# A change to a kernel

A Trainium2 kernel in raw Bass. Each change is traced through the code before it is run; then its result is given, and at the end why.

## The inputs

The reference program's inputs, by name, type and shape:

~~~text
x: float32 [4, 512, 512]
ctx_512: float32 [4, 512, 128]
mask_SxS2_bk1: bool [512, 512]
mask_BxS2_bf0: bool [4, 512]
L0_xattn_Wq: float32 [128, 128]
L0_xattn_bq: float32 [128]
L0_xattn_Wk: float32 [128, 128]
L0_xattn_bk: float32 [128]
L0_ffn_router_w: float32 [512, 8]
L0_ffn_gate_up_w: float32 [8, 512, 512]
L0_ffn_down_w: float32 [8, 256, 512]
L0_ffn_shared_gate_w: float32 [512, 256]
L0_ffn_shared_up_w: float32 [512, 256]
L0_ffn_shared_down_w: float32 [256, 512]
~~~

## The kernel

This version passes the check below. Parts that the changes do not touch are left out, as marked.

~~~python
import numpy as np
import concourse.bass as bass
from concourse import mybir
from contextlib import ExitStack
P = 128
B, S, D, H = 4, 512, 512, 128
T = B * S
TILES = T // P
RT = S // P
KC = D // P
E, K, I = 8, 2, 256
IC = I // P
SHARED = 0
LATE = E // 2 + 2
CH = 2
ROUTED = (K * T + E * (P - 1)) // P
JOBS = TILES + ROUTED
EPS = 1e-5
SCALING = float(H) ** -0.5
BIG = 3e38
MASKED = -1e30
LAG = 2
HEAD = RT + LAG
LOOP_END = B - 1
SCRATCH = 2048
SLOTS = 4
def build(nc, x, ctx, mask, kpad, wq, bq, wk, bk, router_w, gate_up_w, down_w, sg_w, su_w, sd_w, out):
    f32r = mybir.dt.float32r
    f32, bf16, i32, u8 = mybir.dt.float32, mybir.dt.bfloat16, mybir.dt.int32, mybir.dt.uint8
    ALU, ACT, X = mybir.AluOpType, mybir.ActivationFunctionType, mybir.AxisListType.X
    x_t = x.rearrange("b (r p) d -> (b r) p d", p=P)
    out_t = out.rearrange("(t p) d -> t p d", p=P)
    xn_dram = nc.dram_tensor("xn_rows", (T, D), f32, kind="Internal").ap()
    xn_t = xn_dram.rearrange("(t p) d -> t p d", p=P)
    stack = ExitStack()
    with stack:
        def sb(name, shape, dt=f32):
            return stack.enter_context(nc.sbuf_tensor(name, shape, dt))
        def sem(name):
            return stack.enter_context(nc.semaphore(name))
        def sems(name, n=SLOTS):
            return [sem(f"{name}{i}") for i in range(n)]
        LN = E + 1 - LATE
        under = ExitStack()
        def u(name, shape, dt=f32):
            return under.enter_context(nc.sbuf_tensor(name, shape, dt))
# ... lines 47 to 51 left out
        mask_in = u("mask_in", [P, RT, S], u8)
        kpad_in = u("kpad_in", [P, B, S], u8)
# ... lines 54 to 76 left out
        mask_pen = pens[:, 0:RT]
        kpad_pen = pens[:, RT:RT + B]
# ... lines 79 to 86 left out
        xin = sb("xin", [P, SLOTS, D])
# ... lines 88 to 113 left out
        NG = ROUTED + 1
        spare = [0]
        def old(name_, shape):
            n = int(np.prod(shape[1:]))
            at, spare[0] = spare[0], spare[0] + n
            letters = "abc"[:len(shape) - 1]
            return pens[:].rearrange("p r s -> p (r s)").bitcast(f32)[:, at:at + n].rearrange(
                f"p ({' '.join(letters)}) -> p {' '.join(letters)}", **dict(zip(letters[1:], shape[2:])))
        G = old("G", [P, K * TILES, NG])
# ... lines 123 to 126 left out
        rank = old("rank", [P, 2, TILES, E])
# ... lines 128 to 145 left out
        OB = qkT[:].rearrange("p (c j) -> p c j", j=P)
        R = stage[:].rearrange("p s c d -> p (s c d)")[:, 0:K * TILES * 2 * ROUTED].rearrange(
# ... lines 148 to 153 left out
        bank = [stack.enter_context(nc.psum_tensor(f"bank{i}", [P, 512], f32)) for i in range(8)]
# ... lines 155 to 163 left out
        ps_rank = bank[4]
        ps_map = bank[4]
        ld_ctx, ld_small, ld_mask, ld_rw = sem("ld_ctx"), sem("ld_small"), sem("ld_mask"), sem("ld_rw")
        ld_x, st_x2, st_xn = sems("ld_x"), sems("st_x2"), sems("st_xn")
# ... lines 168 to 174 left out
        pen_ready0 = sem("pen_ready0")
        wT_ps, wT_ready, ctxT_ps, ctxT_ready, proj_ps, proj_ready = (
            sem("wT_ps"), sem("wT_ready"), sem("ctxT_ps"), sem("ctxT_ready"), sem("proj_ps"), sem("proj_ready"))
# ... lines 178 to 187 left out
        lg_s, top_s, pexp_s, oh_s, rank_ps, rank_s, map_ps, map_s, table_s = (
            sem("lg_s"), sem("top_s"), sem("pexp_s"), sem("oh_s"), sem("rank_ps"), sem("rank_s"),
            sem("map_ps"), sem("map_s"), sem("table_s"))
# ... lines 191 to 195 left out
        block = stack.enter_context(nc.Block())
        def shift(q, r, by):
            return q + (r + by) // SLOTS, (r + by) % SLOTS
        def before(engine, value):
            if not isinstance(value, int):
                value = engine.snap(engine.to_reg(value))
                engine.wait_ge(c_pool, 1)
            return value
        def num(q, r):
            return SLOTS * q + r
        J0 = TILES // SLOTS
        def early(q):
            return isinstance(q, int) and q < 0
        def third(pair, place, i):
            return pair[0][:, place, CH * i:CH * (i + 1), :] if i < 2 else pair[1][:, place]
        gu_src = gate_up_w.rearrange("e (k p) f -> e p k f", p=P)
        dn_src = down_w.rearrange("e (k p) d -> e p k d", p=P)
        def chunk_number(expert, i):
            return 3 * (expert + 1) + i
        def stage_weights(engine, expert, i):
            c = chunk_number(expert, i)
            engine.wait_ge(hi_s, c - 2)
            engine.wait_ge(lo_s, c - 2)
            src = gu_src[expert, :, CH * i:CH * (i + 1), :] if i < 2 else dn_src[expert]
            for a in range(CH):
                engine.dma_start(stage[:, i, a, :], src[:, a, :]).then_inc(ld_st[i], 16)
        @block.sync
        def _(sp):
            sp.dma_start(wqk[:, 0, :], wq).then_inc(ld_small, 16)
            sp.dma_start(wqk[:, 1, :], wk).then_inc(ld_small, 16)
            sp.dma_start(bqk[:, 0:1], bq.rearrange("(p o) -> p o", o=1)).then_inc(ld_small, 16)
            sp.dma_start(bqk[:, 1:2], bk.rearrange("(p o) -> p o", o=1)).then_inc(ld_small, 16)
            sp.dma_start(ctx_in[:], ctx.rearrange("b (r p) h -> p (b r) h", p=P)).then_inc(ld_ctx, 16)
            for r in range(SLOTS):
                sp.dma_start(xin[:, r, :], x_t[r]).then_inc(ld_x[r], 16)
            sp.dma_start(rw[:], router_w.rearrange("(k p) e -> p k e", p=P)).then_inc(ld_rw, 16)
            for i in range(2):
                for half, w in enumerate((sg_w, su_w)):
                    sp.dma_start(stage[:, i, :, half * I:(half + 1) * I],
                                 w.rearrange("(k p) f -> p k f", p=P)[:, CH * i:CH * (i + 1), :]).then_inc(ld_st[i], 16)
            sp.dma_start(stage[:, 2, 0, :], sd_w.rearrange("(k p) d -> p k d", p=P)[:, 0, :]).then_inc(ld_st[2], 16)
            sp.dma_start(stage[:, 2, 1, :], sd_w.rearrange("(k p) d -> p k d", p=P)[:, 1, :]).then_inc(ld_st[2], 16)
            def weights(expert, i):
                stage_weights(sp, expert, i)
            def attention_io(q, r, last=False):
                t = num(q, r)
                sp.wait_ge(x2_s, t + 1)
                sp.dma_start(out_t[t], x2[:, r, :]).then_inc(st_x2[r], 16)
                if not last:
                    sp.dma_start(xin[:, r, :], x_t[t + SLOTS]).then_inc(ld_x[r], 16)
                sp.wait_ge(xn_s, t + 1)
                sp.dma_start(xn_t[t], xn[:, r, :]).then_inc(st_xn[r], 16)
            for i in range(3):
                weights(0, i)
            with sp.Fori(0, B - 1) as b:
                for r in range(RT):
                    attention_io(b, r)
                    if r < 3:
                        weights(b + 1, r)
            for r in range(RT):
                attention_io(B - 1, r, last=True)
                if r < 3:
                    weights(B, r)
            def shared_load(q, r):
                n = num(q, r)
                if isinstance(q, int) and q == 0:
                    sp.wait_ge(st_x2[r], 16 * B)
                else:
                    sp.wait_ge(y_s, n - SLOTS + 1)
                    sp.wait_ge(jxT_ps, n - SLOTS + 1)
                sp.wait_ge(st_xn[r], 16 * B)
                sp.dma_start(xg[:, r, :], xn_t[n]).then_inc(ld_xg[r], 16)
                sp.dma_start(x2[:, r, :], out_t[n]).then_inc(ld_x2[r], 16)
            def shared_store(q, r):
                n = num(q, r)
                sp.wait_ge(y_s, n + 1)
                sp.dma_start(out_t[n], y[:, r, :]).then_inc(st_y[r], 16)
            for r in range(SLOTS):
                shared_load(0, r)
            with sp.Fori(0, J0 - 1) as q:
                for r in range(SLOTS):
                    shared_store(q, r)
                    shared_load(q + 1, r)
            for r in range(SLOTS):
                shared_store(J0 - 1, r)
        @block.gpsimd
        def _(pool):
            steps = [0]
            def then(ins):
                steps[0] += 1
                ins.then_inc(pool_step, 1)
                pool.wait_ge(pool_step, steps[0])
            g = nc.gpsimd
            then(g.memset(ident[:], 0.0))
            then(g.affine_select(out=ident[:], in_=ident[:], compare_op=ALU.not_equal, fill=1.0, base=0,
                                 pattern=[[-1, P]], channel_multiplier=1))
            g.memset(ones[:], 1.0)
            g.memset(mhalf[:], -0.5).then_inc(c_pool, 1)
            zeros = xT[:].rearrange("p s k t -> p (s k t)")[:, 0:D]
            then(g.memset(zeros, 0.0))
            g.dma_start(out_t[TILES], zeros).then_inc(st_trash, 16)
            pool.wait_ge(ld_mask, 32)
            g.tensor_scalar(mask_pen, mask_in[:], MASKED, None, ALU.mult).then_inc(pen_ready0, 1)
            g.tensor_scalar(kpad_pen, kpad_in[:], MASKED, None, ALU.mult).then_inc(pen_ready0, 1)
            pool.wait_ge(pen_ready0, 2)
            def penalty(q, r):
                if not (isinstance(q, int) and q == 0):
                    pool.wait_ge(max_s, before(pool, num(q, r) - SLOTS + 1))
                g.tensor_tensor(pen[:, r, :], mask_pen[:, r, :], kpad_pen[:, q, :], ALU.add).then_inc(pen_s, 1)
            def inv_std(q, r, stat_s, mv, ve, ve_s, rstd, rstd_s):
                t = num(q, r)
                pool.wait_ge(stat_s, before(pool, t + 1))
                g.tensor_scalar(ve[:, r:r + 1], mv[:, r, 1:2], EPS, None, ALU.add).then_inc(ve_s, 1)
                pool.wait_ge(ve_s, before(pool, t + 1))
                g.tensor_tensor(rstd[:, r:r + 1], ve[:, r:r + 1], mhalf[:], ALU.pow).then_inc(rstd_s, 1)
            def low_part(place, i, c):
                pool.wait_ge(hi_s, before(pool, c + 1))
                g.tensor_tensor(third((gu_lo, dn_lo), place, i), stage[:, i],
                                third((gu_hi, dn_hi), place, i).bitcast(f32), ALU.subtract).then_inc(lo_s, 1)
            def step(q, r, first=False, last=False):
                if not last:
                    nq, nr = shift(q, r, 1)
                    inv_std(nq, nr, xstat, mv1, ve1, ve1_s, rstd1, rstd1_s)
                    penalty(nq, nr)
                if not first:
                    pq, pr = shift(q, r, -1)
                    inv_std(pq, pr, mv2_s, mv2, ve2, ve2_s, rstd2, rstd2_s)
                if r < 3:
                    low_part(q + 1, r, chunk_number(q, r))
            inv_std(0, 0, xstat, mv1, ve1, ve1_s, rstd1, rstd1_s)
            penalty(0, 0)
            for i in range(3):
                low_part(SHARED, i, i)
            step(0, 0, first=True)
            for r in range(1, RT):
                step(0, r)
            with pool.Fori(1, B - 1) as b:
                for r in range(RT):
                    step(b, r)
            for r in range(RT):
                step(B - 1, r, last=(r == RT - 1))
            inv_std(B - 1, RT - 1, mv2_s, mv2, ve2, ve2_s, rstd2, rstd2_s)
            def iota(dst, pattern, base_, mult):
                return g.iota(dst, pattern=pattern, base=base_, channel_multiplier=mult,
                              allow_small_or_imprecise_dtypes=True)
            pool.wait_ge(max_s, TILES)
            g.memset(jprob[:, 0:TILES], 1.0)
            g.memset(jexpert[:, 0:TILES], SHARED)
            iota(idx8, [[0, TILES], [-1, E]], E, 0).then_inc(first_table, 1)
            iota(k128, [[0, E], [P, TILES]], 0, 0)
            iota(a128[:], [[P, NG]], 1, 0)
            iota(tok1[:], [[0, K], [P, TILES]], 1, 1)
            iota(iota1[:], [[1, P]], 1, 0)
            iota(pidx[:], [[0, 1]], T + 1, 1)
            then(g.memset(triangle[:], 1.0))
            g.affine_select(out=triangle[:], in_=triangle[:], compare_op=ALU.is_gt, fill=0.0, base=0,
                            pattern=[[1, P]], channel_multiplier=-1).then_inc(consts_s, 1)
            for i in range(3):
                low_part(B + 1, i, chunk_number(B, i))
            pool.wait_ge(G_s, 1)
            pool.wait_ge(prob_s, 1)
            pool.wait_ge(lo_s, chunk_number(B, 2) + 1)
            then(g.tensor_tensor(R[:, :, 0], G[:, :, 0:ROUTED], G[:, :, 1:NG], ALU.subtract))
            then(g.tensor_tensor(R[:, :, 1], R[:, :, 0],
                                 prob[:].rearrange("p k t -> p (k t)").unsqueeze(2).to_broadcast([P, K * TILES, ROUTED]),
                                 ALU.mult))
            g.tensor_tensor(R[:, :, 0], R[:, :, 0],
                            tok1[:].rearrange("p k t -> p (k t)").unsqueeze(2).to_broadcast([P, K * TILES, ROUTED]),
                            ALU.mult).then_inc(R_s, 1)
            pool.wait_ge(table_s, 1)
            def gather(q, r):
                n = num(q, r)
                pool.wait_ge(jxT_ps, before(pool, n - SLOTS + 1))
                g.tensor_copy(gidx[:, r, :], jgather[:, bass.ds(n - TILES, 1)]).then_inc(gidx_s, 1)
                pool.wait_ge(gidx_s, before(pool, n - TILES + 1))
                g.indirect_dma_start(
                    out=xg[:, r, :], out_offset=None, in_=xn_dram,
                    in_offset=bass.IndirectOffsetOnAxis(ap=gidx[:, r, :], axis=0),
                    bounds_check=T - 1).then_inc(gt_xg[r], 16)
            def scatter(q, r, after_scatter=True):
                n = num(q, r)
                g.tensor_copy(sidx[:, r, :], jscatter[:, bass.ds(n - TILES, 1)]).then_inc(sidx_s, 1)
                pool.wait_ge(sidx_s, before(pool, n - TILES + 1))
                pool.wait_ge(y_s, before(pool, n + 1))
                if after_scatter:
                    pq, pr = shift(q, r, -1)
                    pool.wait_ge(add_y[pr], before(pool, 16 * (pq - J0 + 1)))
                g.indirect_dma_start(
                    out=out, out_offset=bass.IndirectOffsetOnAxis(ap=sidx[:, r, :], axis=0),
                    in_=y[:, r, :], in_offset=None, bounds_check=T + P - 1, compute_op=ALU.add).then_inc(add_y[r], 16)
            for r in range(SLOTS):
                gather(J0, r)
            for r in range(SLOTS):
                pool.wait_ge(st_y[r], 16 * J0)
            pool.wait_ge(st_trash, 16)
            QL = ROUTED // SLOTS
            for r in range(SLOTS):
                scatter(J0, r, after_scatter=(r > 0))
                gather(J0 + 1, r)
            with pool.Fori(J0 + 1, J0 + QL - 1) as q:
                for r in range(SLOTS):
                    scatter(q, r)
                    gather(q + 1, r)
            for r in range(SLOTS):
                scatter(J0 + QL - 1, r)
                if r < ROUTED % SLOTS:
                    gather(J0 + QL, r)
            for r in range(ROUTED % SLOTS):
                scatter(J0 + QL, r)
            for r in range(SLOTS):
                pool.wait_ge(add_y[r], 16 * (QL + (1 if r < ROUTED % SLOTS else 0)))
        @block.scalar
        def _(act):
            a = nc.scalar
            act.dma_start(mask_in[:], mask.rearrange("(r p) s -> p r s", p=P)).then_inc(ld_mask, 16)
            act.dma_start(kpad_in[:].rearrange("p b s -> p (b s)"),
                          kpad.rearrange("b s -> (b s)").partition_broadcast(P)).then_inc(ld_mask, 16)
            act.wait_ge(ld_small, 64)
            a.mul(bqk[:, 0:1], bqk[:, 0:1], SCALING).then_inc(bq_ready, 1)
            act.wait_ge(wT_ps, 1)
            a.copy(wqkT[:].rearrange("p w o -> p (w o)"), ps_proj[0][:, 0:2 * H]).then_inc(wT_ready, 1)
            act.wait_ge(bq_ready, 1)
            for b in range(B):
                act.wait_ge(ctxT_ps, b + 1)
                a.copy(ctxT[:, b % 2, :], ps_ctxT[:]).then_inc(ctxT_ready, 1)
                for w, dst in enumerate((qT, kT)):
                    act.wait_ge(proj_ps, 2 * b + w + 1)
                    a.activation(dst[:, b * S:(b + 1) * S], ps_proj[w][:], ACT.Identity, bias=bqk[:, w:w + 1],
                                 scale=SCALING if w == 0 else 1.0).then_inc(proj_ready, 1)
            def q_copy(q, r):
                t = num(q, r)
                if not (isinstance(q, int) and q == 0):
                    act.wait_ge(score_ps, t - SLOTS + 1)
                a.copy(q_tile[:, r, :], qT[:, bass.ds(P * t, P)]).then_inc(q_ready, 1)
            def expo(q, r):
                t = num(q, r)
                act.wait_ge(nbias_s, t + 1)
                a.activation(sc[:, r, :], sc[:, r, :], ACT.Exp, bias=nbias[:, r:r + 1], scale=rstd1[:, r:r + 1],
                             accum_out=rowsum[:, r:r + 1]).then_inc(exp_s, 1)
            def xnT_copy(q, r):
                t = num(q, r)
                act.wait_ge(xnT_ps, t + 1)
                a.copy(xT[:, r % 2].rearrange("p k t -> p (k t)"), ps_xnT[r % 2][:]).then_inc(xnT_ready, 1)
            def high_part(place, i, c, visit):
                act.wait_ge(ld_st[i], 32 * (visit + 1))
                a.copy(third((gu_hi, dn_hi), place, i), stage[:, i]).then_inc(hi_s, 1)
            def step(q, r, drop_q=False):
                expo(q, r)
                tq, tr = shift(q, r, -2)
                if not early(tq):
                    xnT_copy(tq, tr)
                if not drop_q:
                    q_copy(*shift(q, r, 2))
                if r < 3:
                    high_part(q + 1, r, chunk_number(q, r), q + 1)
            act.wait_ge(proj_ready, 2 * B)
            act.wait_ge(st_trash, 16)
            q_copy(0, 0)
            q_copy(0, 1)
            for i in range(3):
                high_part(SHARED, i, i, 0)
            for t in range(HEAD):
                step(t // RT, t % RT)
            with act.Fori(1, LOOP_END) as b:
                for d in range(RT):
                    step(*shift(b, LAG, d))
            for t in range(TILES - LAG, TILES):
                step(t // RT, t % RT, drop_q=True)
            xnT_copy(B - 1, RT - 2)
            xnT_copy(B - 1, RT - 1)
            act.wait_ge(logit_ps, TILES)
            a.copy(lg[:].rearrange("p t e -> p (t e)"), ps_logit[:, 0:TILES * E]).then_inc(lg_s, 1)
            def x_high(q, r):
                n = num(q, r)
                act.wait_ge(jxT_ps, n + 1)
                if not (isinstance(q, int) and n < 2):
                    act.wait_ge(g_ps, n - 1)
                bank_ = ps_xT[r % 2][:].rearrange("p (k t) -> p k t", k=KC)
                a.copy(x_hi[:, r % 2], bank_).then_inc(xhi_s, 1)
                a.copy(x_bf[:, r % 2], bank_).then_inc(xbf_s, 1)
            def h_high(q, r):
                n = num(q, r)
                act.wait_ge(hT_ps, n + 1)
                if not (isinstance(q, int) and n < 2):
                    act.wait_ge(y_ps, n - 1)
                bank_ = ps_hT[:, 0:I].rearrange("p (c t) -> p c t", c=IC)
                a.copy(h_hi[:, r % 2], bank_).then_inc(hhi_s, 1)
                a.copy(h_bf[:, r % 2], bank_).then_inc(hbf_s, 1)
            def silu(q, r):
                n = num(q, r)
                act.wait_ge(g_ps, n + 1)
                if not (isinstance(q, int) and n < 2):
                    act.wait_ge(hT_ps, n - 1)
                a.activation(h[:, r % 2, :], ps_g[r % 2][:, 0:I], ACT.Silu,
                             scale=jprob[:, bass.ds(n, 1)]).then_inc(silu_s, 1)
            def job_step(q, r, last=False):
                pq, pr = shift(q, r, -1)
                if not early(pq):
                    h_high(pq, pr)
                silu(q, r)
                if not last:
                    x_high(*shift(q, r, 1))
            act.wait_ge(first_table, 1)
            for r in range(SLOTS):
                act.wait_ge(st_xn[r], 16 * B)
            act.wait_ge(logit_ps, TILES)
            x_high(0, 0)
            act.wait_ge(top_s, 1)
            a.activation(pexp[:], top[:], ACT.Exp, scale=-1.0).then_inc(pexp_s, 1)
            for n in range(2):
                job_step(0, n)
                high_part(B + 1, n, chunk_number(B, n), B + 1)
            high_part(B + 1, 2, chunk_number(B, 2), B + 1)
            act.wait_ge(rank_ps, 1)
            a.copy(rank.rearrange("p a t e -> p (a t e)"), ps_rank[:, 0:2 * TILES * E]).then_inc(rank_s, 1)
            for n in range(2, 10):
                job_step(n // SLOTS, n % SLOTS)
            act.wait_ge(map_ps, 1)
            a.copy(amap[:].rearrange("p a j -> p (a j)"), ps_map[:, 0:2 * ROUTED]).then_inc(map_s, 1)
            for i in range(3):
                stage_weights(act, B + 1, i)
            for n in range(10, TILES):
                if n == TILES - 1:
                    act.wait_ge(table_s, 1)
                job_step(n // SLOTS, n % SLOTS)
                for c in range(2 * (n - 10), min(2 * (n - 10) + 2, 3 * LN)):
                    e, i = B + 1 + c // 3, c % 3
                    high_part(e + 1, i, chunk_number(e, i), e + 1)
                for c in range(2 * (n - 10) + 3, min(2 * (n - 10) + 5, 3 * LN)):
                    stage_weights(act, B + 1 + c // 3, c % 3)
            QF = JOBS // SLOTS
            with act.Fori(J0, QF) as q:
                for r in range(SLOTS):
                    job_step(q, r)
            for r in range(JOBS % SLOTS):
                job_step(QF, r, last=(r == JOBS % SLOTS - 1))
            h_high(QF, JOBS % SLOTS - 1)
        @block.vector
        def _(dve):
            v = nc.vector
            def x_stats(q, r):
                dve.wait_ge(ld_x[r], 16 * (q + 1))
                v.bn_stats(bn1[:, r, :], xin[:, r, :]).then_inc(bn1_s, 1)
            def x2_stats(q, r):
                dve.wait_ge(x2_s, num(q, r) + 1)
                v.bn_stats(bn2[:, r, :], x2[:, r, :]).then_inc(bn2_s, 1)
            def aggregate(q, r, bn, bn_s, mv, mv_s):
                dve.wait_ge(bn_s, before(dve, num(q, r) + 1))
                v.bn_aggr(mv[:, r, :], bn[:, r, :]).then_inc(mv_s, 1)
            def raw_scores(q, r):
                t = num(q, r)
                dve.wait_ge(score_ps, t + 1)
                dve.wait_ge(xstat, t + 1)
                v.scalar_tensor_tensor(sc[:, r, :], xin[:, r, :], mv1[:, r, 0:1], ps_score[r % 2][:],
                                       ALU.subtract, ALU.mult).then_inc(raw_s, 1)
            def mask_and_max(q, r):
                t = num(q, r)
                dve.wait_ge(raw_s, before(dve, t + 1))
                dve.wait_ge(pen_s, before(dve, t + 1))
                v.tensor_tensor_reduce(out=sc[:, r, :], in0=sc[:, r, :], in1=pen[:, r, :], scale=1.0, scalar=-BIG,
                                       op0=ALU.add, op1=ALU.max, accum_out=rowmax[:, r:r + 1]).then_inc(max_s, 1)
            def neg_max(q, r):
                t = num(q, r)
                dve.wait_ge(max_s, t + 1)
                dve.wait_ge(rstd1_s, t + 1)
                v.scalar_tensor_tensor(nbias[:, r:r + 1], rowmax[:, r:r + 1], -1.0, rstd1[:, r:r + 1],
                                       ALU.mult, ALU.mult).then_inc(nbias_s, 1)
            def kept_sum(q, r):
                dve.wait_ge(exp_s, num(q, r) + 1)
                v.scalar_tensor_tensor(rowsum[:, r:r + 1], rowmax[:, r:r + 1], MASKED / 2, rowsum[:, r:r + 1],
                                       ALU.is_gt, ALU.mult).then_inc(rsum_s, 1)
            def inv_sum(q, r):
                dve.wait_ge(rsum_s, num(q, r) + 1)
                v.reciprocal(rinv[:, r:r + 1], rowsum[:, r:r + 1]).then_inc(rinv_s, 1)
            def residual(q, r):
                dve.wait_ge(rinv_s, num(q, r) + 1)
                if not (isinstance(q, int) and q == 0):
                    dve.wait_ge(st_x2[r], 16 * q)
                v.scalar_tensor_tensor(x2[:, r, :], sc[:, r, :], rinv[:, r:r + 1], xin[:, r, :],
                                       ALU.mult, ALU.add).then_inc(x2_s, 1)
            def normal(q, r):
                t = num(q, r)
                dve.wait_ge(rstd2_s, t + 1)
                if not (isinstance(q, int) and q == 0):
                    dve.wait_ge(st_xn[r], 16 * q)
                    dve.wait_ge(xnT_ps, t - SLOTS + 1)
                v.tensor_scalar(xn[:, r, :], x2[:, r, :], mv2[:, r, 0:1], rstd2[:, r:r + 1],
                                ALU.subtract, ALU.mult).then_inc(xn_s, 1)
            def step(q, r, last=False):
                one, two = shift(q, r, -1), shift(q, r, -2)
                lag1, lag2 = not early(one[0]), not early(two[0])
                raw_scores(q, r)
                if lag1:
                    kept_sum(*one)
                mask_and_max(q, r)
                if lag1:
                    inv_sum(*one)
                neg_max(q, r)
                if lag1:
                    residual(*one)
                if not last:
                    x_stats(*shift(q, r, 1))
                if lag1:
                    x2_stats(*one)
                if not last:
                    aggregate(*shift(q, r, 1), bn1, bn1_s, mv1, xstat)
                if lag2:
                    normal(*two)
                if lag1:
                    aggregate(*one, bn2, bn2_s, mv2, mv2_s)
            x_stats(0, 0)
            aggregate(0, 0, bn1, bn1_s, mv1, xstat)
            for t in range(HEAD):
                step(t // RT, t % RT)
            with dve.Fori(1, LOOP_END) as b:
                for d in range(RT):
                    step(*shift(b, LAG, d))
            for t in range(TILES - LAG, TILES):
                step(t // RT, t % RT, last=(t == TILES - 1))
            kept_sum(B - 1, RT - 1)
            inv_sum(B - 1, RT - 1)
# ... lines 617 to 622 left out
            def then(ins):
                steps[0] += 1
                ins.then_inc(dve_step, 1)
                dve.wait_ge(dve_step, steps[0])
            def wide(column, shape):
                return column.unsqueeze(2).to_broadcast(shape)
            def choose():
# ... lines 630 to 632 left out
                for k in range(K):
                    then(v.tensor_reduce(top[:, k], src, X, ALU.max))
                    then(v.tensor_tensor(eq, src, wide(top[:, k], [P, TILES, E]), ALU.is_equal))
                    then(v.tensor_tensor(eq, eq, idx8, ALU.mult))
                    then(v.tensor_reduce(best[:], eq, X, ALU.max))
                    then(v.tensor_tensor(oh[:, k], idx8, wide(best[:], [P, TILES, E]), ALU.is_equal))
# ... lines 639 to 643 left out
            def count():
                dve.wait_ge(consts_s, 1)
                dve.wait_ge(rank_s, 1)
                dve.wait_ge(pexp_s, 1)
                then(v.tensor_scalar(prob[:], pexp[:], 1.0, None, ALU.add))
# ... lines 649 to 671 left out
            def job_of_choice():
                then(v.tensor_tensor(G, wide(slots, [P, K * TILES, NG]),
                                     a128[:].unsqueeze(1).to_broadcast([P, K * TILES, NG]), ALU.is_ge))
                v.tensor_reduce(acol[:], G[:, :, 1:NG], X, ALU.add).then_inc(G_s, 1)
                dve.wait_ge(G_s, 1)
                then(v.scalar_tensor_tensor(bcol[:], acol[:], -float(P), slots, ALU.mult, ALU.add))
            def row_of_choice(half):
                c0, c1 = half * TILES, (half + 1) * TILES
                v.tensor_tensor(OB[:, c0:c1], iota1[:].unsqueeze(1).to_broadcast([P, TILES, P]),
                                wide(bcol[:, c0:c1], [P, TILES, P]), ALU.is_equal).then_inc(OB_s, 1)
            def job_experts():
                then(v.tensor_scalar(ntile[:, 0], ntile[:, 3], float(P), 1.0, ALU.mult, ALU.add))
                then(v.tensor_tensor(ecmp[:], wide(a128[:, 0:ROUTED], [P, ROUTED, E]),
                                     ntile[:, 0].unsqueeze(1).to_broadcast([P, ROUTED, E]), ALU.is_ge))
                then(v.tensor_reduce(efl[:], ecmp[:], X, ALU.add))
                v.tensor_scalar(jexpert[:, TILES:JOBS], efl[:], float(E - 1), 1.0, ALU.min, ALU.add)
            def tables():
                dve.wait_ge(map_s, 1)
                then(v.tensor_scalar(hole[:], amap[:, 0], 0.0, None, ALU.is_equal))
                v.tensor_scalar(jgather[:], amap[:, 0], -1.0, 0.0, ALU.add, ALU.max)
                then(v.scalar_tensor_tensor(jf[:], hole[:], pidx[:], amap[:, 0], ALU.mult, ALU.add))
                v.tensor_copy(jprob[:, TILES:JOBS], amap[:, 1])
                v.tensor_scalar(jscatter[:], jf[:], -1.0, None, ALU.add).then_inc(table_s, 1)
            def h_low(q, r):
                n = num(q, r)
                dve.wait_ge(hbf_s, n + 1)
                if not (isinstance(q, int) and n < 2):
                    dve.wait_ge(y_ps, n - 1)
                v.tensor_tensor(h_lo[:, r % 2], ps_hT[:, 0:I].rearrange("p (c t) -> p c t", c=IC),
                                h_hi[:, r % 2].bitcast(f32), ALU.subtract).then_inc(hlo_s, 1)
            def x_low(q, r):
                n = num(q, r)
                dve.wait_ge(xbf_s, n + 1)
                if not (isinstance(q, int) and n < 2):
                    dve.wait_ge(g_ps, n - 1)
                v.tensor_tensor(x_lo[:, r % 2], ps_xT[r % 2][:].rearrange("p (k t) -> p k t", k=KC),
                                x_hi[:, r % 2].bitcast(f32), ALU.subtract).then_inc(xlo_s, 1)
            def low_part(expert, i):
                dve.wait_ge(hi_s, chunk_number(expert, i) + 1)
                v.tensor_tensor(third((gu_lo, dn_lo), expert + 1, i), stage[:, i],
                                third((gu_hi, dn_hi), expert + 1, i).bitcast(f32), ALU.subtract).then_inc(lo_s, 1)
            def gated(q, r):
                n = num(q, r)
                if isinstance(q, int) and n == TILES:
                    dve.wait_ge(table_s, 1)
                dve.wait_ge(silu_s, n + 1)
                v.scalar_tensor_tensor(h[:, r % 2, :], ps_g[r % 2][:, I:2 * I], jprob[:, bass.ds(n, 1)],
                                       h[:, r % 2, :], ALU.mult, ALU.mult).then_inc(h_s, 1)
            def y_out(q, r, shared):
                n = num(q, r)
                dve.wait_ge(y_ps, n + 1)
                if isinstance(q, int) and 0 < q <= J0:
                    dve.wait_ge(st_y[r], 16 * q)
                elif not isinstance(q, int) or q > J0:
                    dve.wait_ge(add_y[r], 16 * (q - J0))
                if shared:
                    dve.wait_ge(ld_x2[r], 16 * (q + 1))
                    v.tensor_tensor(y[:, r, :], ps_y[r % 2][:], x2[:, r, :], ALU.add).then_inc(y_s, 1)
                else:
                    v.tensor_copy(y[:, r, :], ps_y[r % 2][:]).then_inc(y_s, 1)
            def job_step(q, r, shared=False, last=False):
                pq, pr = shift(q, r, -1)
                if not early(pq):
                    h_low(pq, pr)
                gated(q, r)
                if not last:
                    x_low(*shift(q, r, 1))
                if not early(pq):
                    y_out(pq, pr, shared)
# ... lines 741 to 757 left out
            for n in range(8, 11):
                job_step(n // SLOTS, n % SLOTS, shared=True)
            tables()
            for n in range(11, TILES + 1):
                c0 = 2 * (n - 11)
                for c in range(c0, min(c0 + 2, 3 * LN)):
                    low_part(B + 1 + c // 3, c % 3)
                job_step(n // SLOTS, n % SLOTS, shared=True)
            QF = JOBS // SLOTS
            for r in range(1, SLOTS):
                job_step(J0, r)
            with dve.Fori(J0 + 1, QF) as q:
                for r in range(SLOTS):
                    job_step(q, r)
            for r in range(JOBS % SLOTS):
                job_step(QF, r, last=(r == JOBS % SLOTS - 1))
            lq, lr = QF, JOBS % SLOTS - 1
            h_low(lq, lr)
            y_out(lq, lr, False)
        @block.tensor
        def _(pe):
            tn = nc.tensor
            pe.wait_ge(c_pool, 1)
            pe.wait_ge(ld_small, 64)
            for w in range(2):
                last = tn.transpose(ps_proj[0][:, w * H:(w + 1) * H], wqk[:, w, :], ident[:])
            last.then_inc(wT_ps, 1)
            pe.wait_ge(ld_ctx, 16)
            for b in range(B):
                if b:
                    pe.wait_ge(ctxT_ready, b)
                for r in range(RT):
                    last = tn.transpose(ps_ctxT[:, r * P:(r + 1) * P], ctx_in[:, b * RT + r, :], ident[:])
                last.then_inc(ctxT_ps, 1)
                if b == 0:
                    pe.wait_ge(wT_ready, 1)
                pe.wait_ge(ctxT_ready, b + 1)
                for w in range(2):
                    if b:
                        pe.wait_ge(proj_ready, 2 * b - 1 + w)
                    tn.matmul(ps_proj[w][:], wqkT[:, w, :], ctxT[:, b % 2, :], start=True, stop=True).then_inc(proj_ps, 1)
            pe.wait_ge(proj_ready, 2 * B)
            pe.wait_ge(ld_rw, 16)
            def scores(q, r):
                t = num(q, r)
                pe.wait_ge(q_ready, t + 1)
                if not (isinstance(q, int) and num(q, r) < 2):
                    pe.wait_ge(raw_s, t - 1)
                tn.matmul(ps_score[r % 2][:], q_tile[:, r, :], kT[:, bass.ds(S * q, S)], start=True,
                          stop=True).then_inc(score_ps, 1)
            def xn_transpose(q, r):
                t = num(q, r)
                pe.wait_ge(xn_s, t + 1)
                if not (isinstance(q, int) and num(q, r) < 2):
                    pe.wait_ge(xnT_ready, t - 1)
                for k in range(KC):
                    last = tn.transpose(ps_xnT[r % 2][:, k * P:(k + 1) * P], xn[:, r, k * P:(k + 1) * P], ident[:])
                last.then_inc(xnT_ps, 1)
            def logits(q, r):
                t = num(q, r)
                pe.wait_ge(xnT_ready, t + 1)
                for k in range(KC):
                    last = tn.matmul(ps_logit[:, bass.ds(E * t, E)], xT[:, r % 2, k, :], rw[:, k, :],
                                     start=(k == 0), stop=(k == KC - 1))
                last.then_inc(logit_ps, 1)
            def step(q, r, last=False):
                if not last:
                    scores(*shift(q, r, 1))
                pq, pr = shift(q, r, -2)
                if not early(pq):
                    xn_transpose(pq, pr)
                    logits(pq, pr)
            scores(0, 0)
            for t in range(HEAD):
                step(t // RT, t % RT)
            with pe.Fori(1, LOOP_END) as b:
                for d in range(RT):
                    step(*shift(b, LAG, d))
            for t in range(TILES - LAG, TILES):
                step(t // RT, t % RT, last=(t == TILES - 1))
            for r in (RT - 2, RT - 1):
                xn_transpose(B - 1, r)
                logits(B - 1, r)
            def x_transpose(q, r):
                n = num(q, r)
                if isinstance(q, int) and q < J0:
                    pe.wait_ge(ld_xg[r], 16 * (q + 1))
                else:
                    pe.wait_ge(gt_xg[r], 16 * (q - J0 + 1))
                if not (isinstance(q, int) and num(q, r) < 2):
                    pe.wait_ge(xlo_s, n - 1)
                for k in range(KC):
                    last = tn.transpose(ps_xT[r % 2][:, k * P:(k + 1) * P], xg[:, r, k * P:(k + 1) * P], ident[:])
                last.then_inc(jxT_ps, 1)
            def expert(n):
                return pe.value_load(jexpert[0:1, bass.ds(n, 1)], min_val=0, max_val=E)
            def gate_up(q, r, e):
                n = num(q, r)
                pe.wait_ge(xhi_s, n + 1)
                if not (isinstance(q, int) and num(q, r) < 2):
                    pe.wait_ge(h_s, n - 1)
                for k in range(KC):
                    tn.matmul(ps_g[r % 2][:], x_hi[:, r % 2, k, :], gu_hi[:, e, k, :], start=(k == 0), stop=False)
                pe.wait_ge(xbf_s, n + 1)
                for k in range(KC):
                    tn.matmul(ps_g[r % 2][:], x_bf[:, r % 2, k, :], gu_lo[:, e, k, :], start=False, stop=False)
                pe.wait_ge(xlo_s, n + 1)
                for k in range(KC):
                    last = tn.matmul(ps_g[r % 2][:], x_lo[:, r % 2, k, :], gu_hi[:, e, k, :], start=False,
                                     stop=(k == KC - 1))
                last.then_inc(g_ps, 1)
            def h_transpose(q, r):
                n = num(q, r)
                pe.wait_ge(h_s, n + 1)
                if not (isinstance(q, int) and num(q, r) == 0):
                    pe.wait_ge(hlo_s, n)
                    pe.wait_ge(hbf_s, n)
                for c in range(IC):
                    last = tn.transpose(ps_hT[:, c * P:(c + 1) * P], h[:, r % 2, c * P:(c + 1) * P], ident[:])
                last.then_inc(hT_ps, 1)
            def down(q, r):
# ... lines 879 to 892 left out
                last.then_inc(y_ps, 1)
            def job_step(q, r, last=False):
                pq, pr = shift(q, r, -1)
                e = expert(num(q, r))
                if not early(pq):
                    h_transpose(pq, pr)
                gate_up(q, r, e)
                if not last:
                    x_transpose(*shift(q, r, 1))
                if not early(pq):
                    down(pq, pr)
# ... lines 904 to 912 left out
            tn.matmul(ps_rank[:, TILES * E:2 * TILES * E], ones[:], ohs[:].rearrange("p t e -> p (t e)"),
                      start=True, stop=True).then_inc(rank_ps, 1)
            for n in range(2, 10):
                job_step(n // SLOTS, n % SLOTS)
# ... lines 917 to 927 left out
            QF = JOBS // SLOTS
# ... lines 929 to 935 left out
_INS = ['x', 'ctx_512', 'mask_SxS2_bk1', 'mask_BxS2_bf0', 'L0_xattn_Wq', 'L0_xattn_bq', 'L0_xattn_Wk',
        'L0_xattn_bk', 'L0_ffn_router_w', 'L0_ffn_gate_up_w', 'L0_ffn_down_w', 'L0_ffn_shared_gate_w',
        'L0_ffn_shared_up_w', 'L0_ffn_shared_down_w']
def kernel(**inputs):
# ... lines 940 to 943 left out
    for name in _INS:
        a = np.ascontiguousarray(inputs[name])
        arrays[f"in_{name}"] = a
        args.append(nc.dram_tensor(f"in_{name}", a.shape, mybir.dt.from_np(a.dtype), kind="ExternalInput").ap())
    args.append(nc.dram_tensor("out_rows", (T + P, D), mybir.dt.float32, kind="ExternalOutput").ap())
# ... lines 949 to 952 left out
~~~

## The check

Each version is built for the chip and then run in the instruction-level simulator with its race detector on. The run must end, and the outputs must be finite and agree with the reference within bounds. A version can fail by a data race, a semaphore race, a deadlock, NaN or inf, wrong values, a read of memory that it has not written, or a refusal by the build. The simulator fills memory that was never written with NaN and refuses most reads of bytes that still belong to an earlier tile.

## Change 1, to the kernel above

~~~diff
--- before.py
+++ after.py
@@ -226,7 +226,7 @@
             sp.dma_start(bqk[:, 0:1], bq.rearrange("(p o) -> p o", o=1)).then_inc(ld_small, 16)
             sp.dma_start(bqk[:, 1:2], bk.rearrange("(p o) -> p o", o=1)).then_inc(ld_small, 16)
             sp.dma_start(ctx_in[:], ctx.rearrange("b (r p) h -> p (b r) h", p=P)).then_inc(ld_ctx, 16)
-            for r in range(SLOTS):
+            for r in range(2):
                 sp.dma_start(xin[:, r, :], x_t[r]).then_inc(ld_x[r], 16)
             sp.dma_start(rw[:], router_w.rearrange("(k p) e -> p k e", p=P)).then_inc(ld_rw, 16)
             for i in range(2):
@@ -235,6 +235,8 @@
                                  w.rearrange("(k p) f -> p k f", p=P)[:, CH * i:CH * (i + 1), :]).then_inc(ld_st[i], 16)
             sp.dma_start(stage[:, 2, 0, :], sd_w.rearrange("(k p) d -> p k d", p=P)[:, 0, :]).then_inc(ld_st[2], 16)
             sp.dma_start(stage[:, 2, 1, :], sd_w.rearrange("(k p) d -> p k d", p=P)[:, 1, :]).then_inc(ld_st[2], 16)
+            for r in range(2, SLOTS):
+                sp.dma_start(xin[:, r, :], x_t[r]).then_inc(ld_x[r], 16)
             def weights(expert, i):
                 stage_weights(sp, expert, i)
             def attention_io(q, r, last=False):
@@ -245,17 +247,15 @@
                     sp.dma_start(xin[:, r, :], x_t[t + SLOTS]).then_inc(ld_x[r], 16)
                 sp.wait_ge(xn_s, t + 1)
                 sp.dma_start(xn_t[t], xn[:, r, :]).then_inc(st_xn[r], 16)
-            for i in range(3):
-                weights(0, i)
             with sp.Fori(0, B - 1) as b:
                 for r in range(RT):
                     attention_io(b, r)
                     if r < 3:
-                        weights(b + 1, r)
+                        weights(b, r)
             for r in range(RT):
                 attention_io(B - 1, r, last=True)
                 if r < 3:
-                    weights(B, r)
+                    weights(B - 1, r)
             def shared_load(q, r):
                 n = num(q, r)
                 if isinstance(q, int) and q == 0:
@@ -272,7 +272,12 @@
                 sp.dma_start(out_t[n], y[:, r, :]).then_inc(st_y[r], 16)
             for r in range(SLOTS):
                 shared_load(0, r)
-            with sp.Fori(0, J0 - 1) as q:
+            for r in range(SLOTS):
+                shared_store(0, r)
+                shared_load(1, r)
+                if r < 3:
+                    weights(B, r)
+            with sp.Fori(1, J0 - 1) as q:
                 for r in range(SLOTS):
                     shared_store(q, r)
                     shared_load(q + 1, r)
@@ -294,9 +299,6 @@
             zeros = xT[:].rearrange("p s k t -> p (s k t)")[:, 0:D]
             then(g.memset(zeros, 0.0))
             g.dma_start(out_t[TILES], zeros).then_inc(st_trash, 16)
-            pool.wait_ge(ld_mask, 32)
-            g.tensor_scalar(mask_pen, mask_in[:], MASKED, None, ALU.mult).then_inc(pen_ready0, 1)
-            g.tensor_scalar(kpad_pen, kpad_in[:], MASKED, None, ALU.mult).then_inc(pen_ready0, 1)
             pool.wait_ge(pen_ready0, 2)
             def penalty(q, r):
                 if not (isinstance(q, int) and q == 0):
@@ -312,28 +314,28 @@
                 pool.wait_ge(hi_s, before(pool, c + 1))
                 g.tensor_tensor(third((gu_lo, dn_lo), place, i), stage[:, i],
                                 third((gu_hi, dn_hi), place, i).bitcast(f32), ALU.subtract).then_inc(lo_s, 1)
-            def step(q, r, first=False, last=False):
-                if not last:
+            def step(q, r):
+                fixed = isinstance(q, int)
+                if not (fixed and num(q, r) + 1 >= TILES):
                     nq, nr = shift(q, r, 1)
                     inv_std(nq, nr, xstat, mv1, ve1, ve1_s, rstd1, rstd1_s)
-                    penalty(nq, nr)
-                if not first:
+                if not (fixed and num(q, r) == 0):
                     pq, pr = shift(q, r, -1)
                     inv_std(pq, pr, mv2_s, mv2, ve2, ve2_s, rstd2, rstd2_s)
                 if r < 3:
-                    low_part(q + 1, r, chunk_number(q, r))
+                    low_part(q, r, chunk_number(q - 1, r))
+                if not (fixed and num(q, r) + 2 >= TILES):
+                    penalty(*shift(q, r, 2))
             inv_std(0, 0, xstat, mv1, ve1, ve1_s, rstd1, rstd1_s)
             penalty(0, 0)
-            for i in range(3):
-                low_part(SHARED, i, i)
-            step(0, 0, first=True)
-            for r in range(1, RT):
+            penalty(0, 1)
+            for r in range(RT):
                 step(0, r)
             with pool.Fori(1, B - 1) as b:
                 for r in range(RT):
                     step(b, r)
             for r in range(RT):
-                step(B - 1, r, last=(r == RT - 1))
+                step(B - 1, r)
             inv_std(B - 1, RT - 1, mv2_s, mv2, ve2, ve2_s, rstd2, rstd2_s)
             def iota(dst, pattern, base_, mult):
                 return g.iota(dst, pattern=pattern, base=base_, channel_multiplier=mult,
@@ -350,8 +352,8 @@
             then(g.memset(triangle[:], 1.0))
             g.affine_select(out=triangle[:], in_=triangle[:], compare_op=ALU.is_gt, fill=0.0, base=0,
                             pattern=[[1, P]], channel_multiplier=-1).then_inc(consts_s, 1)
-            for i in range(3):
-                low_part(B + 1, i, chunk_number(B, i))
+            for c in range(6):
+                low_part(B + c // 3, c % 3, chunk_number(B - 1, c))
             pool.wait_ge(G_s, 1)
             pool.wait_ge(prob_s, 1)
             pool.wait_ge(lo_s, chunk_number(B, 2) + 1)
@@ -415,7 +417,7 @@
             act.wait_ge(wT_ps, 1)
             a.copy(wqkT[:].rearrange("p w o -> p (w o)"), ps_proj[0][:, 0:2 * H]).then_inc(wT_ready, 1)
             act.wait_ge(bq_ready, 1)
-            for b in range(B):
+            def projections(b):
                 act.wait_ge(ctxT_ps, b + 1)
                 a.copy(ctxT[:, b % 2, :], ps_ctxT[:]).then_inc(ctxT_ready, 1)
                 for w, dst in enumerate((qT, kT)):
@@ -439,23 +441,26 @@
             def high_part(place, i, c, visit):
                 act.wait_ge(ld_st[i], 32 * (visit + 1))
                 a.copy(third((gu_hi, dn_hi), place, i), stage[:, i]).then_inc(hi_s, 1)
-            def step(q, r, drop_q=False):
+            def step(q, r, drop_q=False, project=None):
+                if not drop_q:
+                    q_copy(*shift(q, r, 2))
                 expo(q, r)
                 tq, tr = shift(q, r, -2)
                 if not early(tq):
                     xnT_copy(tq, tr)
-                if not drop_q:
-                    q_copy(*shift(q, r, 2))
+                if project is not None:
+                    projections(project)
                 if r < 3:
-                    high_part(q + 1, r, chunk_number(q, r), q + 1)
-            act.wait_ge(proj_ready, 2 * B)
+                    high_part(q, r, chunk_number(q - 1, r), q)
+            projections(0)
             act.wait_ge(st_trash, 16)
+            act.wait_ge(proj_ready, 2)
             q_copy(0, 0)
             q_copy(0, 1)
-            for i in range(3):
-                high_part(SHARED, i, i, 0)
             for t in range(HEAD):
-                step(t // RT, t % RT)
+                if t == 2:
+                    act.wait_ge(proj_ready, 2 * B)
+                step(t // RT, t % RT, project=t + 1 if t + 1 < B else None)
             with act.Fori(1, LOOP_END) as b:
                 for d in range(RT):
                     step(*shift(b, LAG, d))
@@ -502,14 +507,13 @@
             x_high(0, 0)
             act.wait_ge(top_s, 1)
             a.activation(pexp[:], top[:], ACT.Exp, scale=-1.0).then_inc(pexp_s, 1)
-            for n in range(2):
-                job_step(0, n)
-                high_part(B + 1, n, chunk_number(B, n), B + 1)
-            high_part(B + 1, 2, chunk_number(B, 2), B + 1)
-            act.wait_ge(rank_ps, 1)
-            a.copy(rank.rearrange("p a t e -> p (a t e)"), ps_rank[:, 0:2 * TILES * E]).then_inc(rank_s, 1)
-            for n in range(2, 10):
+            for n in range(10):
+                if n == 2:
+                    act.wait_ge(rank_ps, 1)
+                    a.copy(rank.rearrange("p a t e -> p (a t e)"), ps_rank[:, 0:2 * TILES * E]).then_inc(rank_s, 1)
                 job_step(n // SLOTS, n % SLOTS)
+                if n < 6:
+                    high_part(B + n // 3, n % 3, chunk_number(B - 1, n), B + n // 3)
             act.wait_ge(map_ps, 1)
             a.copy(amap[:].rearrange("p a j -> p (a j)"), ps_map[:, 0:2 * ROUTED]).then_inc(map_s, 1)
             for i in range(3):
@@ -603,6 +607,9 @@
                     normal(*two)
                 if lag1:
                     aggregate(*one, bn2, bn2_s, mv2, mv2_s)
+            dve.wait_ge(ld_mask, 32)
+            v.tensor_scalar(mask_pen, mask_in[:], MASKED, None, ALU.mult).then_inc(pen_ready0, 1)
+            v.tensor_scalar(kpad_pen, kpad_in[:], MASKED, None, ALU.mult).then_inc(pen_ready0, 1)
             x_stats(0, 0)
             aggregate(0, 0, bn1, bn1_s, mv1, xstat)
             for t in range(HEAD):
@@ -783,7 +790,7 @@
                 last = tn.transpose(ps_proj[0][:, w * H:(w + 1) * H], wqk[:, w, :], ident[:])
             last.then_inc(wT_ps, 1)
             pe.wait_ge(ld_ctx, 16)
-            for b in range(B):
+            def projections(b):
                 if b:
                     pe.wait_ge(ctxT_ready, b)
                 for r in range(RT):
@@ -796,8 +803,6 @@
                     if b:
                         pe.wait_ge(proj_ready, 2 * b - 1 + w)
                     tn.matmul(ps_proj[w][:], wqkT[:, w, :], ctxT[:, b % 2, :], start=True, stop=True).then_inc(proj_ps, 1)
-            pe.wait_ge(proj_ready, 2 * B)
-            pe.wait_ge(ld_rw, 16)
             def scores(q, r):
                 t = num(q, r)
                 pe.wait_ge(q_ready, t + 1)
@@ -820,21 +825,29 @@
                     last = tn.matmul(ps_logit[:, bass.ds(E * t, E)], xT[:, r % 2, k, :], rw[:, k, :],
                                      start=(k == 0), stop=(k == KC - 1))
                 last.then_inc(logit_ps, 1)
-            def step(q, r, last=False):
+            def step(q, r, last=False, project=None):
                 if not last:
-                    scores(*shift(q, r, 1))
+                    scores(*shift(q, r, 2))
                 pq, pr = shift(q, r, -2)
                 if not early(pq):
                     xn_transpose(pq, pr)
                     logits(pq, pr)
+                if project is not None:
+                    projections(project)
+            projections(0)
+            pe.wait_ge(proj_ready, 2)
             scores(0, 0)
+            scores(0, 1)
+            pe.wait_ge(ld_rw, 16)
             for t in range(HEAD):
-                step(t // RT, t % RT)
+                if t == 2:
+                    pe.wait_ge(proj_ready, 2 * B)
+                step(t // RT, t % RT, project=t + 1 if t + 1 < B else None)
             with pe.Fori(1, LOOP_END) as b:
                 for d in range(RT):
                     step(*shift(b, LAG, d))
             for t in range(TILES - LAG, TILES):
-                step(t // RT, t % RT, last=(t == TILES - 1))
+                step(t // RT, t % RT, last=True)
             for r in (RT - 2, RT - 1):
                 xn_transpose(B - 1, r)
                 logits(B - 1, r)
~~~

### Trace

1. Hunks in order.
- SP preload: `xin` slots 0 and 1 load early, slots 2 and 3 after the shared weights (`ld_x`, `ld_st`).
- SP `weights`: the three `weights(0, i)` go, and the visits move one batch later (`stage`, `hi_s`, `lo_s`).
- SP shared phase: trip 0 is peeled, with `weights(B, r)` added.
- Pool: both `tensor_scalar` penalty builds and `wait_ge(ld_mask, 32)` go. `step` reorders, `penalty` runs two tiles ahead, `low_part` is one place later, and six `low_part` calls come at the end.
- ACT: `projections(b)` becomes a function; `q_copy` precedes `expo`; new `project` argument; a wait on `proj_ready` at `t == 2`; `high_part` shifts.
- ACT shared phase: `rank` copy at n == 2, six `high_part` calls.
- DVE: builds `mask_pen` and `kpad_pen`.
- PE: `projections(b)` as a function, `scores` two ahead, `ld_rw` wait later, a wait on `proj_ready` at `t == 2`.

2. Preload. Does a reader of `xin` lose its order? `x_stats` waits `ld_x[r] >= 16 * (q + 1)`. Each slot still has one initial load, with its own semaphore and no wait in front of it on SP. Slots 2 and 3 arrive later but complete. Closed by that wait.

3. Weight chunks. `chunk_number(expert, i)` is `3 * (expert + 1) + i`.
- ACT and Pool in batch q use `chunk_number(q - 1, r)`, so q = 0 gives 0, 1, 2; q = 1 gives 3, 4, 5; q = 3 gives 9, 10, 11. Places are q, so place 0 (SHARED) takes chunks 0 to 2.
- SP in batch 0 issues `weights(0, 0)`, chunk 3, which waits `hi_s >= 1` and `lo_s >= 1`. Both readers of chunk 0 are then finished with `stage[:, 0]`.
- ACT chunk 3 waits `ld_st[0] >= 32 * 2` (visit 1). The initial two loads give 32 and `weights(0, 0)` adds 32, which is 64. The count agrees.
- Last: chunk 15 is loaded by `weights(4, 0)` in the shared phase, with waits of 13 on both semaphores. ACT chunk 12 at n = 0 needs visit 4, 160: initial 32 plus four visits (experts 0 to 3) of 32 is 160. Chunk 15 needs 192, supplied by `weights(B, 0)`. Counts agree.

4. The penalty build on DVE. `mask_in` and `kpad_in` are u8 in SBUF and the outputs are SBUF slices, which the engine can access. `dve.wait_ge(ld_mask, 32)` precedes the reads, and 32 is the full count of the two ACT-issued loads. Pool reads after `pool.wait_ge(pen_ready0, 2)`. Two increments of one, both needed for 2. Closed by that line.

5. Penalty two ahead. `penalty(t + 2)` waits `max_s >= t + 2 - 4 + 1 = t - 1`, so tile t - 2, the slot's former user, is done. `penalty(0, 0)` and `(0, 1)` come before step 0. DVE at tile 2 waits `pen_s >= 3`, which Pool step 0 supplies after `low_part(0, 0, 0)`, which waits `hi_s >= 1` from ACT step 0. Order is consistent.

6. PE scores two ahead. `scores(t + 2)` waits `q_ready >= t + 3` and, from tile 2, `raw_s >= t + 1`. The bank `ps_score[r % 2]` held tile t, whose read is the (t + 1)-th `raw_s`. ACT `q_copy(t + 2)` waits `score_ps >= t - 1`, so slot tile t - 2 has been read. Closed by these waits.

7. Projections by hand, first trips, B = 4, RT = 4, HEAD = 6. Each `projections(b)` on ACT makes two `proj_ready` increments.
- Before the loop: `projections(0)`, so `proj_ready` = 2. `act.wait_ge(proj_ready, 2)` passes, then `q_copy(0, 0)` and `q_copy(0, 1)`.
- t = 0: `project` = 1. PE step 0 issues `scores(0, 2)` and then `projections(1)`. `scores(0, 2)` needs `q_ready` 3 (ACT copies first) and `raw_s` 1 (DVE tile 0). ACT reaches `projections(1)` after `expo(0, 0)`. DVE supplies `nbias_s` 1 with `pen_s` 1 and `rstd1_s` 1. `proj_ready` = 4.
- t = 1: `project` = 2. The same chain, `scores(0, 3)` needing `raw_s` 2. `proj_ready` = 6.
- Within these trips: `ctxT[:, b % 2]` for b = 2 is rewritten after `ctxT_ps >= 3`, behind the b = 0 matmuls in PE order. The b = 1 matmuls wait `proj_ready` 1 and 2. Which banks back `ps_proj`, `ps_ctxT` and `ps_score`, and what overlays the `under` buffers, is left out.

8. The trip t = 2. The condition `project=t + 1 if t + 1 < B else None` gives 3 at t = 2. Does `projections(3)` run before the new wait? The code is:
`if t == 2:` / `act.wait_ge(proj_ready, 2 * B)` / `step(t // RT, t % RT, project=...)`.
The wait comes before `step`. It asks for 8. The value is 6, from three calls of two increments each. The missing two come from `a.activation(dst[...]...).then_inc(proj_ready, 1)` inside `projections(3)`, which ACT would run within the step behind this wait.

9. Could another engine supply the two? The only printed increment of `proj_ready` is that ACT activation. PE only waits on it, and it has the same block: `if t == 2: pe.wait_ge(proj_ready, 2 * B)` before its own step 2, so PE never issues the b = 3 transposes and matmuls either. ACT waits for itself.

10. How the rest runs out. DVE finishes step 2 (`score_ps` 3, `exp_s` 2, and `pen_s` 3 exist) and `raw_scores(0, 3)` with `score_ps` 4. Then `kept_sum(0, 2)` waits `exp_s >= 3`, which ACT never makes. Pool stops in its step 2: `low_part(0, 2, 2)` waits `hi_s >= 3`, with `hi_s` at 2. SP stops on tile 2, `x2_s >= 3`. Nothing remains runnable.

11. Remaining places, briefly. `ld_rw` is now awaited before PE's loop, so `logits` is covered. `q_copy` of batch 0 touches qT columns 0 to 511, while later projections write columns from 512 on. The matmuls read `kT` columns 0 to 511 for q = 0. These do not overlap. The peeled SP trip counts `shared_load(1, r)` once, and the loop starts at 1.

12. Weighing. The self-wait of step 8 is reached on every schedule, at tile 2, in a run whose printed accesses up to there are ordered. A collision through the unseen bank map would be only possible. The forecast is that the run stops with ACT and PE waiting for `proj_ready` 8 at value 6.

Verdict before the run: it deadlocks (chance of passing: 2 in 100).

### Result

The version deadlocked.

~~~text
DeadlockException: Deadlock detected!
simulate(): machine quiescent with 13 timeline(s) still parked — deadlock:
  Core 0: ACT waits for an instruction of its own.
  The program has branches, so an instruction said to be still to come may never run.
  Core 0: ACT is stuck at I-1103 (EventSemaphore, just before kernel.py:431): proj_ready (Sem150) is 6 and must be >= 8. ACT I-1112 (Activation, kernel.py:425) would add 1, but comes 5 instructions after this wait, on the same engine; 1 more instruction would add to it.
  Core 0: PE is stuck at I-2598 (EventSemaphore, just before kernel.py:811): proj_ready (Sem150) is 6 and must be >= 8. ACT I-1112 (Activation, kernel.py:425) would add 1, but comes 5 instructions after I-1103, where AC
~~~

## Trying a fix

Step 8 found this: ACT I-1103 is the wait for `2 * B` = 8 at value 6, and I-1112 belongs to `projections(3)` behind it; PE I-2598 matches. Tile 4, touched at `t == 2`, needs only batch 1; the full wait belongs at `t == 3`.

~~~diff
--- before.py
+++ after.py
@@ -459,6 +459,6 @@
             q_copy(0, 1)
             for t in range(HEAD):
-                if t == 2:
-                    act.wait_ge(proj_ready, 2 * B)
+                if t in (2, 3):
+                    act.wait_ge(proj_ready, 2 * (t + 1))
                 step(t // RT, t % RT, project=t + 1 if t + 1 < B else None)
             with act.Fori(1, LOOP_END) as b:
@@ -841,6 +841,6 @@
             pe.wait_ge(ld_rw, 16)
             for t in range(HEAD):
-                if t == 2:
-                    pe.wait_ge(proj_ready, 2 * B)
+                if t in (2, 3):
+                    pe.wait_ge(proj_ready, 2 * (t + 1))
                 step(t // RT, t % RT, project=t + 1 if t + 1 < B else None)
             with pe.Fori(1, LOOP_END) as b:
~~~

At `t == 2` the wait asks for 6, made by `projections(0)` to `projections(2)`; at `t == 3` it asks for 8, after `projections(3)`. Batch 1 is first read at t = 2, batch 2 at t = 6 and batch 3 at t = 10, so each read follows its wait. The new risk is a fault the deadlock hid: `projections(3)` now runs beside `xn_transpose(0, 0)`, and the left-out bank map might make them share a bank. Passing is likelier. Chance of passing: 80 in 100.

The patched version passed the check.

The run confirms both hunks together; neither was tried alone, and no chip ran the patched version. The patch cures the fault and keeps the interleaved projections. The 6 at `t == 2` covers batch 2, first read at t = 6, so 4 would have sufficed there; In ACT's order both extra increments stand ahead of its wait, and PE's step 2 needs `q_ready >= 5`, which ACT makes behind that wait. The forecast's overlap is not there: on PE `projections(3)` stands behind `logits(0, 0)`, which waits for `xnT_ready >= 1`, made by ACT's copy out of `ps_xnT[0]`. What can run beside `projections(3)` is DVE's reads of `ps_score` for tiles 3 and 4. Whether those banks are shared rests on left-out lines; the passing run showed no fault from it.

## Why change 1 failed

An engine that runs its instructions in order cannot pass a wait whose missing increments come only from its own later instructions, or from instructions on another engine that need those later instructions first. The rule follows from the code and the message. Before the change, the wait for `2 * B` stood behind all four projections. A chip would hang too (not run); the Trainium skill's page on debugging hangs names unsatisfiable semaphore waits as a usual cause.

The trace in hindsight. The forecast was right. Step 8 decided it, and step 9 ruled out another source. Step 10 is false in one place, which does not touch the verdict: SP does not reach tile 2. On tile 1 it passes `x2_s >= 2` and stops at `xn_s >= 2`, because `normal(0, 1)` comes in DVE's step 3, behind `kept_sum(0, 2)`. The stops of DVE and Pool in step 10 recount correctly, though the excerpt of the message prints only the ACT and PE entries. Step 1's "one place later" is loose wording: in batch q `low_part` now takes place q where it took q + 1, so each place is filled one batch later. Step 7 left open the banks and the overlay of the `under` buffers, which rest on left-out lines. The failing run settles nothing past ACT's and PE's waits at t = 2; the patched version keeps the projection order and passed the check.

To carry over. When work that raises a semaphore is moved from before a loop into its trips, count the increments made before each remaining wait on that semaphore, and check that the wait does not stand ahead of its own engine's missing increments, or of work on its own engine that another engine needs before it can make them.
